# A change to a kernel

A Trainium2 kernel in raw Bass. Each change is traced through the code before it is run; then its result is given, and at the end why.

## The inputs

From the reference program:

~~~python
kernel_name = 'mk_perceiver_d1_seqx_r4_2daf17'
~~~

The reference program's inputs, by name, type and shape:

~~~text
x: float32 [64, 32, 256]
ctx_1024: float32 [64, 257, 256]
L0_xattn_Wq: float32 [256, 256]
L0_xattn_bq: float32 [256]
L0_xattn_Wk: float32 [256, 256]
L0_xattn_bk: float32 [256]
L0_xattn_Wv: float32 [256, 256]
L0_xattn_bv: float32 [256]
L0_xattn_Wr: float32 [256, 256]
L0_xattn_br: float32 [256]
L0_attn_W_q: float32 [32, 256]
L0_attn_W_k: float32 [32, 256]
L0_attn_gain: float32 [256]
L0_attn_bias: float32 [256]
L0_attn_log_mix: float32 []
L0_attn_log_scale: float32 []
L0_ffn_Wr: float32 [256, 8]
L0_ffn_W1: float32 [8, 256, 1024]
L0_ffn_b1: float32 [8, 1024]
L0_ffn_W2: float32 [8, 1024, 256]
L0_ffn_b2: float32 [8, 256]
~~~

## The kernel

This version passes the check below. Parts that the changes do not touch are left out, as marked.

~~~python
from contextlib import ExitStack
import numpy as np
import concourse.bass as bass
from concourse import mybir
F32 = mybir.dt.float32
BF16 = mybir.dt.bfloat16
I32 = mybir.dt.int32
ALU = mybir.AluOpType
ACT = mybir.ActivationFunctionType
AX = mybir.AxisListType
B, T, D, C = 64, 32, 256, 257
P = 128
DC = D // P
TOK = B * T
NG = TOK // P
BG = P // T
CF = C - 1
CC = CF // P
E, F = 8, 1024
FC = F // P
H = 32
NBLK = TOK // P + E - 1
VALUES = 6
TOP = 8
EPS = 1e-5
INV_2PI = float(1.0 / (2.0 * np.pi))
TWO_PI = 6.283185
ROUND = float(3 << 22)
LOWEST = -3.4028234663852886e38
PICKED = 3.0e38
UNPICKED = -1.0e9
OUTSIDE = -3.0e38
STAGES = 5
PEELED = 6
def at_least(eng, sem, count):
    if not isinstance(count, int) or count > 0:
        eng.wait_ge(sem, count)
def settle(eng, sem):
    eng.wait_ge(sem, 1)
def in_register(eng, count):
    return count if isinstance(count, int) else eng.to_reg(count)
def upto(value, most):
    return min(value, most) if isinstance(value, int) else value
def groups(k, parity, behind):
    g = 2 * k + parity - behind
    if isinstance(g, int) and not 0 <= g < NG:
        return None
    return g, (parity - behind) % 2, k + (parity - behind) // 2
def run_steps(eng, step):
    for s in range(PEELED):
        step(s // 2, s % 2)
    with eng.Fori(0, (NG - 2 - PEELED) // 4) as i:
        for k in (PEELED // 2 + 2 * i, PEELED // 2 + 2 * i + 1):
            step(k, 0)
            step(k, 1)
    for s in range(NG - 2, NG + STAGES - 1):
        step(s // 2, s % 2)
def run_blocks(eng, step):
    for j in range(2):
        step(j, j, 0)
    with eng.Fori(1, (NBLK - 3) // 2) as k:
        step(2 * k, 0, k)
        step(2 * k + 1, 1, k)
    for j in range(NBLK - 3, NBLK):
        step(j, j % 2, j // 2)
def perceiver_layer(nc, a, out):
    ctx = ExitStack()
    with ctx:
        def sb(name, shape, dt=F32):
            return ctx.enter_context(nc.sbuf_tensor(name, shape, dt))
        def ps(name):
            return ctx.enter_context(nc.psum_tensor(name, [P, 512], F32))
        def sem(name):
            return ctx.enter_context(nc.semaphore(name))
        xn3_dram = nc.dram_tensor("normal_tokens", [TOK, D], F32, kind="Internal").ap()
        x2_dram = nc.dram_tensor("residual_tokens", [TOK, D], F32, kind="Internal").ap()
        X = sb("X", [P, NG, D])
        XF = sb("XF", [P, 2 * F + 8 * D])
# ... lines 79 to 83 left out
        def room(n):
            used[0] += n
            assert used[0] <= E * FC * D
            return W2[:, used[0] - n:used[0]]
        ctx_rows = [room(BG * CC * D).rearrange("p (j c d) -> p j c d", j=BG, c=CC) for _ in range(2)]
        ctx_T = room(DC * BG * CF).rearrange("p (c n) -> p c n", c=DC)
        khat = [room(DC * BG * C).rearrange("p (r j n) -> p r j n", r=DC, j=BG) for _ in range(2)]
        turns = [room(512) for _ in range(2)]
        frac = [room(512) for _ in range(2)]
        bias_rows = room(F + D)
        ctx_last = sb("ctx_last", [P, 2, D])
        ident = sb("ident", [P, P])
        tri = sb("tri", [P, P], BF16)
        ones = sb("ones", [P, P], BF16)
        causal = sb("causal", [P, P])
        pickable = sb("pickable", [P, P])
        unpicked = sb("unpicked", [P, P])
        minus_half = sb("minus_half", [P, 1])
        Wk, WkT, Wr = (room(DC * D).rearrange("p (c n) -> p c n", c=DC) for _ in range(3))
        Wkr = sb("Wkr", [P, DC, D])
        Wq = sb("Wq", [P, DC, D])
        Wv = sb("Wv", [P, DC, D])
        bq = sb("bq", [P, DC])
        bk = sb("bk", [P, DC])
        br = sb("br", [P, DC])
        bkr = sb("bkr", [P, DC])
        bv = sb("bv", [P, D])
        Wqk = sb("Wqk", [2 * H, D])
        WqkT = sb("WqkT", [P, DC, 2 * H])
        Wroute = sb("Wroute", [P, DC, E])
        gain = spare[:, 0:D]
        gbias = sb("gbias", [P, D])
        gain_msg = sb("gain_msg", [P, D])
        gain_self = sb("gain_self", [P, D])
        logs = sb("logs", [P, 2])
        sc = sb("sc", [P, 12])
        b_parts = sb("b_parts", [P, F + D], BF16)
        last_rows = spare[0:B, D:2 * D]
        last_T, last_turns, last_frac = (spare[:, 2 * D + i * P:2 * D + (i + 1) * P].rearrange("p (c n) -> p c n", c=DC)
                                         for i in range(3))
        khat_last = sb("khat_last", [P, DC, B])
        st1, st2, st3 = (sb(f"st{i}", [P, 6]) for i in (1, 2, 3))
        mv1, mv2, mv3 = (sb(f"mv{i}", [P, 2]) for i in (1, 2, 3))
        ve1, ve2, ve3 = (sb(f"ve{i}", [P, 1]) for i in (1, 2, 3))
        rs1, rs2, rs3 = (sb(f"rs{i}", [P, 1]) for i in (1, 2, 3))
        xn = sb("xn", [P, 2, D])
        xn3 = sb("xn3", [P, 2, D])
        xnT = sb("xnT", [P, DC, P])
        qT = sb("qT", [P, DC, P])
        nmaxA = sb("nmaxA", [P, 1])
        sumA = sb("sumA", [P, 1])
        rsumA = sb("rsumA", [P, 1])
        probs = sb("probs", [P, C])
        probsT = sb("probsT", [P, CC, P])
        o_norm = sb("o_norm", [P, D])
        o_T = sb("o_T", [P, DC, P])
        h = sb("h", [P, 2, D])
        hg = sb("hg", [P, 2, D])
        hT = sb("hT", [P, DC, P])
        qB = sb("qB", [H, P])
        kB = sb("kB", [H, P])
        simm = sb("simm", [P, P])
        top8 = sb("top8", [P, TOP])
        marked = sb("marked", [P, P])
        pick = sb("pick", [P, P], I32)
        scoreB = sb("scoreB", [P, 2, P])
        nmaxB = sb("nmaxB", [P, 2])
        expB = sb("expB", [P, P])
        sumB = sb("sumB", [P, 1])
        rsumB = sb("rsumB", [P, 1])
        att = sb("att", [P, P])
        attT = sb("attT", [P, P])
        y_msg = sb("y_msg", [P, D])
        y = sb("y", [P, D])
        gel = sb("gel", [P, D])
        xn3T = sb("xn3T", [P, DC, P])
        logits = sb("logits", [P, NG, E])
        rt = [t.rearrange("p (g e) -> p g e", g=NG) for t in (y_msg[:, 0:P], y_msg[:, P:2 * P], y[:, 0:P])]
        onehot = sb("onehot", [P, NG, E], BF16)
        per_token = sb("per_token", [P, 3, NG])
        p_max = sb("p_max", [P, NG])
        routed = hg[:].rearrange("p b n -> p (b n)")
        at = np.cumsum([0, 2 * NG, NG, NG, NG, VALUES * NBLK, 2 * NBLK]).tolist()
# ... lines 167 to 184 left out
        blk_i = sb("blk_i", [P, NBLK], I32)
        blk = sb("blk", [P, NBLK])
        past = gel[:, 0:NBLK * E].rearrange("p (n e) -> p n e", n=NBLK)
        expert = sb("expert", [P, NBLK])
        expert_i = sb("expert_i", [P, NBLK], I32)
        row_i = XF[:, 0:P].bitcast(I32)
        lane_i = XF[:, P:2 * P].bitcast(I32)
        few_i = XF[:, 2 * P:2 * P + 2 * NG + 1].bitcast(I32)
        in_lane = XF[:, 0:NG * P // 2].bitcast(BF16).rearrange("p (g n) -> p g n", g=NG)
        in_blk = XF[:, F:F + NG * VALUES * NBLK // 2].bitcast(BF16).rearrange("p (g v n) -> p g v n", g=NG, v=VALUES)
        row_e = sb("row_e", [P, P])
        f_sel = simm[:].bitcast(BF16).rearrange("p (b n) -> p b n", b=2)
        f_h = XF[:, 0:F]
        f_hT = XF[:, F:2 * F]
        f_in, f_inT, f_out, f_x2 = (XF[:, 2 * F + 2 * i * D:2 * F + 2 * (i + 1) * D].rearrange("p (b n) -> p b n", b=2)
                                    for i in range(4))
        pT = [ps("pT0"), ps("pT1")]
        pK = [ps("pK0"), ps("pK1")]
        b4, b5, b6, b7 = ps("b4"), ps("b5"), ps("b6"), ps("b7")
        p_score = b4[:, 0:C]
        p_pT = b4[:, 0:CF]
        p_oT = b4[:, 0:D]
        p_xnT = b5[:, 0:D]
        p_sim = b5[:, 0:P]
        p_scoreB = b5[:, 0:P]
        p_msg = b5[:, 0:D]
        p_hT = b6[:, 0:D]
        p_qk = b6[0:2 * H, 0:P]
        p_q = b6[:, 0:D]
        p_a = b6[:, 0:D]
        p_o = b7[:, 0:D]
        p_xn3T = b7[:, 0:D]
        p_route = b7[:, 0:E]
        p_in = (b6[:, 0:D], b7[:, 0:D])
        p_out = (b4[:, 0:D], b5[:, 0:D])
        names = """consts wk_ld wqk_ld w_ld x_ld xrest_ld last_ld bias_ld logs_ld w1_ld w2_ld
            wkT_tr wkT_cp wkr_mm wkr_cp wqkT_tr wqkT_cp bkr_mm bkr_sum bkr_cp lastT_tr lastT_cp lastK_mm
            last_turn last_whole last_fr khat_last_r scal_act scal_dve gains bias_split
            ctxT_tr ctxT0_cp ctxT1_cp kproj turns_r whole_r frac_r khat_r klast_r
            st1_r mv1_r ve1_r rs1_r xn_r xb_r xnT_tr xnT_cp qproj q_r
            scoresA nmaxA_r probsA rsumA_r last_r pT_tr pT_cp pv o_r oT_tr oT_cp aproj x1_r
            st2_r mv2_r ve2_r rs2_r h_r hg_m hg_r hT_tr hT_cp sim_mm qk_mm qk_cp
            simm_r top_r marked_r pick_r base_r scoreB_mm selected nmaxB_r
            probsB rsumB_r att_r attT_cp msg_mm ymsg_r y_r gelu_r x2_r
            st3_r mv3_r ve3_r rs3_r xn3_r xn3T_tr xn3T_cp route_mm logits_r
            route route_exp rank_mm in_blk_r in_lane_r in_values_r slot_mm token_r expert_r in_at_r x2_at_r out_at_r
            f_sel_r f_inT_tr f_inT_cp f_h_mm f_gelu f_hT_tr f_hT0_cp f_hT1_cp f_y_mm f_y_cp""".split()
        S = {n: sem(n) for n in names}
        ctx_ld = [sem("ctx_ld0"), sem("ctx_ld1")]
        last_row_ld = [sem("last_row_ld0"), sem("last_row_ld1")]
        f_in_ld = [sem("f_in_ld0"), sem("f_in_ld1")]
        f_y_st = [sem("f_y_st0"), sem("f_y_st1")]
        f_x2_ld = [sem("f_x2_ld0"), sem("f_x2_ld1")]
        kept = [sem("kept0"), sem("kept1")]
        block = ctx.enter_context(nc.Block())
        CTX_LOADS = CC
        W_LOADS = 7
        made_at = {}
        x_v = a["x"].rearrange("(g j) t d -> (j t) g d", j=BG)
        out_v = out.rearrange("b t d -> (b t) d")
        c_in = a["ctx_1024"]
        def col(v):
            return v.rearrange("(c p) -> p c", p=P)
        def rows(w):
            return w.rearrange("(c p) n -> p c n", p=P)
        def group_of(t, g):
            return t[:, bass.ds(g, 1), :].rearrange("p o d -> p (o d)")
        @block.gpsimd
        def _(pool):
            n = [0]
            def made(ins):
                n[0] += 1
                ins.then_inc(S["consts"], 1)
                pool.wait_ge(S["consts"], n[0])
            def keep(t, pattern, base, mult, cmp, fill):
                made(pool.affine_select(t, t, pattern, cmp, fill, base=base, channel_multiplier=mult))
            def rstd(g, mv, ve, rs, mv_r, ve_r, rs_r):
                count = in_register(pool, g + 1)
                settle(pool, S["consts"])
                pool.wait_ge(S[mv_r], count)
                pool.tensor_scalar(ve[:], mv[:, 1:2], EPS, None, ALU.add).then_inc(S[ve_r], 1)
                pool.wait_ge(S[ve_r], g + 1)
                pool.tensor_tensor(rs[:], ve[:], minus_half[:], ALU.pow).then_inc(S[rs_r], 1)
            def add_bv(g):
                pool.wait_ge(S["xn_r"], g + 1)
                pool.tensor_tensor(group_of(X, g), group_of(X, g), bv[:], ALU.add).then_inc(S["xb_r"], 1)
            made(pool.memset(ident[:], 0.0))
            keep(ident[:], [[-1, P]], 0, 1, ALU.not_equal, 1.0)
            made_at["ident"] = n[0]
            made(pool.memset(minus_half[:], -0.5))
            made(pool.memset(bias_rows, 0.0))
            made_at["bias_rows"] = n[0]
            rstd(0, mv1, ve1, rs1, "mv1_r", "ve1_r", "rs1_r")
            made(pool.memset(ones[:], 1.0))
            made(pool.memset(tri[:], 1.0))
            keep(tri[:], [[1, P]], 0, -1, ALU.is_gt, 0.0)
            made(pool.iota(order_i[:], [[-1, E]], base=E, channel_multiplier=0))
            made(pool.tensor_copy(order_w[:], order_i[:]))
            made(pool.iota(blk_i[:], [[1, NBLK]], base=0, channel_multiplier=0))
            made(pool.tensor_copy(blk[:], blk_i[:]))
            made(pool.memset(one8[:], 1.0))
            for q in range(0, P, 32):
                made(pool.iota(row_i[q:q + 32, :], [[0, P]], base=0, channel_multiplier=1))
            made(pool.tensor_copy(row_e[:], row_i))
            made(pool.iota(lane_i, [[1, P]], base=0, channel_multiplier=0))
            made(pool.tensor_copy(lane, lane_i))
            made(pool.iota(few_i[:, 0:NG], [[1, NG]], base=0, channel_multiplier=0))
            made(pool.tensor_copy(values[:, :, 0], few_i[:, 0:NG]))
            made(pool.iota(few_i[:, NG:2 * NG], [[0, NG]], base=0, channel_multiplier=1))
            made(pool.tensor_copy(values[:, :, 1], few_i[:, NG:2 * NG]))
            made(pool.memset(values[:, :, 2], 1.0))
            made(pool.iota(few_i[:, 2 * NG:], [[0, 1]], base=2 * TOK, channel_multiplier=1))
            made(pool.tensor_copy(pad_row[:], few_i[:, 2 * NG:]))
            made_at["routing"] = n[0]
            pool.wait_ge(S["w_ld"], 16 * W_LOADS)
            add_bv(0)
            def late_constants():
                pool.wait_ge(S["scal_dve"], 3)
                pool.tensor_scalar(gain_msg[:], gain, sc[:, 3:4], None, ALU.mult).then_inc(S["gains"], 1)
                pool.tensor_scalar(gain_self[:], gain, sc[:, 2:3], None, ALU.mult).then_inc(S["gains"], 1)
                for t, start, fill in ((causal, 0.0, LOWEST), (pickable, PICKED, 1.0), (unpicked, UNPICKED, OUTSIDE)):
                    v = t[:].rearrange("p (j n) -> p j n", j=BG)
                    made(pool.memset(t[:], start))
                    keep(v, [[-T, BG], [0, T]], 0, 1, ALU.is_ge, fill)
                    keep(v, [[T, BG], [0, T]], T - 1, -1, ALU.is_ge, fill)
                    if t is not unpicked:
                        keep(v, [[-T, BG], [-1, T]], 0, 1, ALU.is_gt, fill)
                made_at["masks"] = n[0]
                pool.wait_ge(S["gains"], 2)
            def step(k, parity):
                now, one, two, three, four, coming = (groups(k, parity, n) for n in (0, 1, 2, 3, 4, -1))
                if now:
                    g, b, _ = now
                    if isinstance(g, int) and g == 0:
                        pool.wait_ge(S["khat_last_r"], 1)
                    settle(pool, S["consts"])
                    at_least(pool, S["scoresA"], g - 1)
                    pool.tensor_copy(khat[b][:, :, :, CF], khat_last[:, :, bass.ds(g * BG, BG)]
                                     ).then_inc(S["klast_r"], 1)
                if two:
                    rstd(two[0], mv2, ve2, rs2, "mv2_r", "ve2_r", "rs2_r")
                if two:
                    g, b, _ = two
                    count = in_register(pool, g - 1)
                    settle(pool, S["consts"])
                    at_least(pool, S["probsB"], count)
                    pool.tensor_copy(scoreB[:, b, :], unpicked[:]).then_inc(S["base_r"], 1)
                if coming:
                    rstd(coming[0], mv1, ve1, rs1, "mv1_r", "ve1_r", "rs1_r")
                if one:
                    g, b, q = one
                    counts = [in_register(pool, n) for n in (g + 1, 16 * BG * (q + 1))]
                    settle(pool, S["consts"])
                    at_least(pool, S["oT_tr"], g)
                    pool.wait_ge(last_row_ld[b], counts[1])
# ... lines 340 to 346 left out
                if two:
                    g, b, _ = two
                    pool.wait_ge(S["h_r"], g + 1)
                    at_least(pool, S["y_r"], g - 1)
                    pool.tensor_tensor(hg[:, b, :], h[:, b, :], gain_self[:], ALU.mult).then_inc(S["hg_m"], 1)
                    pool.wait_ge(S["hg_m"], g + 1)
                    pool.tensor_tensor(hg[:, b, :], hg[:, b, :], gbias[:], ALU.add).then_inc(S["hg_r"], 1)
                if isinstance(k, int) and 2 * k + parity == 0:
                    late_constants()
            run_steps(pool, step)
# ... lines 357 to 363 left out
            def next_in(j, b):
                count = in_register(pool, j - 1)
                settle(pool, S["consts"])
                at_least(pool, S["f_inT_tr"], count)
                pool.tensor_copy(in_at[:, b:b + 1], token_i[:, 0, bass.ds(j, 1)]).then_inc(S["in_at_r"], 1)
                count = in_register(pool, j + 1)
                settle(pool, S["consts"])
                pool.wait_ge(S["in_at_r"], count)
                pool.indirect_dma_start(f_in[:, b, :], None, xn3_dram,
                                        bass.IndirectOffsetOnAxis(ap=in_at[:, b:b + 1], axis=0)
                                        ).then_inc(f_in_ld[b], 16)
            def next_x2(j, b):
                count = in_register(pool, j - 1)
                settle(pool, S["consts"])
                at_least(pool, S["f_y_cp"], count)
                pool.tensor_copy(x2_at[:, b:b + 1], token_i[:, 0, bass.ds(j, 1)]).then_inc(S["x2_at_r"], 1)
                count = in_register(pool, j + 1)
                settle(pool, S["consts"])
                pool.wait_ge(S["x2_at_r"], count)
                pool.indirect_dma_start(f_x2[:, b, :], None, x2_dram,
                                        bass.IndirectOffsetOnAxis(ap=x2_at[:, b:b + 1], axis=0)
                                        ).then_inc(f_x2_ld[b], 16)
            def store(j, b):
                count = in_register(pool, j + 1)
                settle(pool, S["consts"])
                pool.wait_ge(S["f_y_cp"], count)
                pool.tensor_copy(out_at[:, b:b + 1], token_i[:, 1, bass.ds(j, 1)]).then_inc(S["out_at_r"], 1)
                count = in_register(pool, j + 1)
                settle(pool, S["consts"])
                pool.wait_ge(S["out_at_r"], count)
                pool.indirect_dma_start(out_v, bass.IndirectOffsetOnAxis(ap=out_at[:, b:b + 1], axis=0),
                                        f_out[:, b, :], None, bounds_check=TOK - 1, oob_is_err=False
                                        ).then_inc(f_y_st[b], 16)
            def block_io(j, b, k):
                more = not isinstance(j, int)
                if more or j + 2 < NBLK:
                    next_in(j + 2, b)
                if more or j > 0:
                    store(j - 1, 1 - b)
                    if more or j + 1 < NBLK:
                        next_x2(j + 1, 1 - b)
# ... lines 405 to 417 left out
        def _(sp):
            def load_ctx(g, b):
                for i in range(CC):
                    sp.dma_start(ctx_rows[b][:, :, i, :],
                                 c_in[bass.ds(g * BG, BG), i * P:(i + 1) * P, :].rearrange("j p d -> p j d")
                                 ).then_inc(ctx_ld[b], 16)
            def load_last(g, b):
                for j in range(BG):
                    sp.dma_start(ctx_last[j * T:(j + 1) * T, b, :],
                                 c_in[bass.ds(g * BG + j, 1), CF, :].to_broadcast([T, D])).then_inc(last_row_ld[b], 16)
# ... lines 428 to 435 left out
            sp.dma_start(X[:, 2:NG, :], x_v[:, 2:NG, :]).then_inc(S["xrest_ld"], 16)
            sp.wait_ge(S["consts"], made_at["bias_rows"])
            for i in range(3):
                at = slice(32 * i, 32 * i + E)
                sp.dma_start(bias_rows[at, 0:F], a["L0_ffn_b1"]).then_inc(S["bias_ld"], 16)
                sp.dma_start(bias_rows[at, F:F + D], a["L0_ffn_b2"]).then_inc(S["bias_ld"], 16)
            def load_w1(e):
                sp.dma_start(W1[:, bass.ds(e, 1)].rearrange("p e c f -> p (e c) f"),
                             a["L0_ffn_W1"][bass.ds(e, 1)].rearrange("e (c p) f -> p (e c) f", p=P)
                             ).then_inc(S["w1_ld"], 16)
            def keep(g, b):
                sp.wait_ge(S["xn3_r"], g + 1)
                sp.dma_start(xn3_dram[bass.ds(g * P, P), :], xn3[:, b, :]).then_inc(kept[b], 16)
                sp.dma_start(x2_dram[bass.ds(g * P, P), :], group_of(X, g)).then_inc(kept[b], 16)
            def next_group(g, b):
                sp.wait_ge(S["pv"], g - 1)
                load_ctx(g, b)
                sp.wait_ge(S["last_r"], g - 1)
                load_last(g, b)
                if not isinstance(g, int) or g >= 5:
                    keep(g - 5, 1 - b)
            for g in range(2, PEELED):
# ... lines 458 to 475 left out
        def _(v):
            def stats(g, st, st_r):
                v.bn_stats(st[:], group_of(X, g)).then_inc(S[st_r], 1)
            def moments(g, st, mv, st_r, mv_r):
                count = in_register(v, g + 1)
                settle(v, S["consts"])
                v.wait_ge(S[st_r], count)
                v.bn_aggr(mv[:], st[:]).then_inc(S[mv_r], 1)
            def normal(g, dst, mv, rs, rs_r, done):
                v.wait_ge(S[rs_r], g + 1)
                v.tensor_scalar(dst, group_of(X, g), mv[:, 0:1], rs[:, 0:1], ALU.subtract, ALU.mult
                                ).then_inc(S[done], 1)
            def stats_x(g):
                if isinstance(g, int) and g in (0, 2):
                    v.wait_ge(S["x_ld" if g == 0 else "xrest_ld"], 16)
                settle(v, S["consts"])
                at_least(v, S["rs1_r"], g)
                stats(g, st1, "st1_r")
            def normal_x(g, b):
                at_least(v, S["xnT_tr"], g - 1)
                normal(g, xn[:, b, :], mv1, rs1, "rs1_r", "xn_r")
            v.wait_ge(S["wkT_tr"], 1)
            v.tensor_copy(WkT.rearrange("p c n -> p (c n)"), pT[0][:]).then_inc(S["wkT_cp"], 1)
            stats_x(0)
            moments(0, st1, mv1, "st1_r", "mv1_r")
            v.wait_ge(S["wkr_mm"], 1)
            v.tensor_scalar(Wkr[:].rearrange("p c n -> p (c n)"), pK[0][:], INV_2PI, None, ALU.mult
                            ).then_inc(S["wkr_cp"], 1)
            v.wait_ge(S["bkr_mm"], 1)
            v.tensor_tensor(bkr[:], b4[:, 0:DC], br[:], ALU.add).then_inc(S["bkr_sum"], 1)
            v.wait_ge(S["bkr_sum"], 1)
            v.tensor_scalar(bkr[:], bkr[:], INV_2PI, 0.25, ALU.mult, ALU.add).then_inc(S["bkr_cp"], 1)
            v.wait_ge(S["wqkT_tr"], 1)
            v.tensor_copy(WqkT[:].rearrange("p c n -> p (c n)"), b5[:, 0:DC * 2 * H]).then_inc(S["wqkT_cp"], 1)
            v.wait_ge(S["lastT_tr"], 1)
            v.tensor_copy(last_T.rearrange("p c n -> p (c n)"), b7[:, 0:DC * B]).then_inc(S["lastT_cp"], 1)
            normal_x(0, 0)
            v.wait_ge(S["lastK_mm"], 1)
            v.wait_ge(S["bkr_cp"], 1)
            for r in range(DC):
                v.tensor_scalar(last_turns[:, r, :], b6[:, r * B:(r + 1) * B], bkr[:, r:r + 1], None, ALU.add
                                ).then_inc(S["last_turn"], 1)
            v.wait_ge(S["last_turn"], 2)
            v.tensor_scalar(last_frac, last_turns, ROUND, ROUND, ALU.add, ALU.subtract
                            ).then_inc(S["last_whole"], 1)
            v.wait_ge(S["last_whole"], 1)
            v.tensor_tensor(last_frac, last_turns, last_frac, ALU.subtract).then_inc(S["last_fr"], 1)
            v.wait_ge(S["scal_act"], 1)
            v.tensor_scalar(sc[:, 1:2], sc[:, 0:1], 1.0, None, ALU.add).then_inc(S["scal_dve"], 1)
            v.wait_ge(S["scal_dve"], 1)
            v.reciprocal(sc[:, 2:3], sc[:, 1:2]).then_inc(S["scal_dve"], 1)
            v.wait_ge(S["scal_dve"], 2)
            v.tensor_scalar(sc[:, 3:4], sc[:, 2:3], -1.0, 1.0, ALU.mult, ALU.add).then_inc(S["scal_dve"], 1)
            v.tensor_scalar(sc[:, 8:9], logs[:, 1:2], 0.0, 0.01, ALU.max, ALU.add).then_inc(S["scal_dve"], 1)
            v.wait_ge(S["scal_act"], 4)
            v.wait_ge(S["scal_dve"], 4)
            v.tensor_tensor(sc[:, 9:10], sc[:, 7:8], sc[:, 8:9], ALU.add).then_inc(S["scal_dve"], 1)
            v.wait_ge(S["scal_dve"], 5)
            def whole(g, u):
                b = u % 2
                v.wait_ge(S["turns_r"], 4 * g + u + 1)
                at_least(v, S["khat_r"], 4 * g + u - 1)
                v.tensor_scalar(frac[b], turns[b], ROUND, ROUND, ALU.add, ALU.subtract).then_inc(S["whole_r"], 1)
            def fraction(g, u):
                b = u % 2
                v.wait_ge(S["whole_r"], 4 * g + u + 1)
                v.tensor_tensor(frac[b], turns[b], frac[b], ALU.subtract).then_inc(S["frac_r"], 1)
            def ctx_T_copy(g, half):
                v.wait_ge(S["ctxT_tr"], 4 * g + 2 * half + 1)
                at_least(v, S["kproj"], 4 * g + 2 * half - 2)
                v.tensor_copy(ctx_T[:, 0, half * 512:(half + 1) * 512], pT[0][:]).then_inc(S["ctxT0_cp"], 1)
            def split_biases(third):
                def part(rows, n):
                    v.tensor_copy(b_parts[rows, :], bias_rows[rows, :]).then_inc(S["bias_split"], 1)
                    v.wait_ge(S["bias_split"], n)
                def rest(rows, n):
                    v.tensor_tensor(bias_rows[rows, :], bias_rows[rows, :], b_parts[rows, :], ALU.subtract
                                    ).then_inc(S["bias_split"], 1)
                    v.wait_ge(S["bias_split"], n)
# ... lines 555 to 564 left out
            def step(k, parity):
# ... lines 566 to 568 left out
                if two:
                    g, b, _ = two
                    settle(v, S["consts"])
                    v.wait_ge(S["x1_r"], g + 1)
                    at_least(v, S["rs2_r"], g)
                    stats(g, st2, "st2_r")
                if now:
                    g, b, _ = now
# ... lines 577 to 579 left out
                if two:
                    moments(two[0], st2, mv2, "st2_r", "mv2_r")
                if four:
                    g, b, _ = four
                    v.wait_ge(S["ymsg_r"], g + 1)
                    v.wait_ge(S["hg_r"], g + 1)
                    at_least(v, S["gelu_r"], g)
                    v.tensor_tensor(y[:], y_msg[:], hg[:, b, :], ALU.add).then_inc(S["y_r"], 1)
# ... lines 588 to 591 left out
                if two:
                    g, b, _ = two
                    at_least(v, S["msg_mm"], g - 1)
                    at_least(v, S["hg_m"], g - 1)
                    normal(g, h[:, b, :], mv2, rs2, "rs2_r", "h_r")
                if three:
                    g, b, _ = three
# ... lines 599 to 613 left out
                if coming:
                    normal_x(coming[0], coming[1])
                if isinstance(k, int) and 1 <= 2 * k + parity <= 3:
                    split_biases(2 * k + parity - 1)
                if four:
# ... lines 619 to 633 left out
                if two:
                    g, b, _ = two
                    if isinstance(g, int) and g == 0:
                        v.wait_ge(S["consts"], made_at["masks"])
                    v.wait_ge(S["sim_mm"], g + 1)
                    v.tensor_tensor(simm[:], p_sim, causal[:], ALU.add).then_inc(S["simm_r"], 1)
                if now:
                    whole(now[0], 0)
                if two:
                    g, b, _ = two
                    settle(v, S["consts"])
                    v.wait_ge(S["simm_r"], g + 1)
                    v.max(top8[:], simm[:]).then_inc(S["top_r"], 1)
                if now:
# ... lines 648 to 715 left out
            def then(ins):
                n[0] += 1
                ins.then_inc(S["route"], 1)
                v.wait_ge(S["route"], n[0])
            def per_group(t):
                return t.rearrange("p (g o) -> p g o", o=1).to_broadcast([P, NG, E])
            def per_expert(t):
                return t.rearrange("p (o e) -> p o e", o=1).to_broadcast([P, NG, E])
            v.wait_ge(S["consts"], made_at["routing"])
            v.wait_ge(S["logits_r"], NG)
            then(v.tensor_reduce(per_token[:, 0, :], logits[:], AX.X, ALU.max))
# ... lines 727 to 760 left out
            def each_blk(t, gs):
                return t[:, gs].rearrange("p (g o) -> p g o", o=1).to_broadcast([P, NG // 2, NBLK])
# ... lines 763 to 778 left out
            v.wait_ge(S["slot_mm"], 1)
            then(v.tensor_copy(by_slot.rearrange("p v n -> p (v n)"), b6[:, 0:VALUES * NBLK]))
            then(v.scalar_tensor_tensor(token[:, 0, :], by_slot[:, 0, :], float(P), by_slot[:, 1, :],
                                        ALU.mult, ALU.add))
# ... lines 783 to 789 left out
            def select(j, b):
                v.tensor_scalar(f_sel[:, b, :], row_e[:], expert[:, bass.ds(j, 1)], None, ALU.is_equal
                                ).then_inc(S["f_sel_r"], 1)
            def in_T(j, b):
                v.wait_ge(S["f_inT_tr"], j + 1)
                at_least(v, S["f_h_mm"], 2 * (j - 1))
                v.tensor_copy(f_inT[:, b, :], p_in[b]
                              ).then_inc(S["f_inT_cp"], 1)
            def expert_block(j, b, k):
                v.wait_ge(S["f_hT_tr"], 2 * j + 1)
                at_least(v, S["f_y_mm"], j)
                v.tensor_copy(f_hT[:, 0:512], pT[0][:]).then_inc(S["f_hT0_cp"], 1)
                if not isinstance(j, int) or j + 2 < NBLK:
                    in_T(j + 2, b)
                v.wait_ge(S["f_y_mm"], j + 1)
                v.wait_ge(f_x2_ld[b], 16 * (k + 1))
                at_least(v, f_y_st[b], 16 * k)
                v.scalar_tensor_tensor(f_out[:, b, :], p_out[b], p_slot[:, bass.ds(j, 1)], f_x2[:, b, :],
                                       ALU.mult, ALU.add).then_inc(S["f_y_cp"], 1)
                if not isinstance(j, int) or j + 2 < NBLK:
                    select(j + 2, b)
            v.wait_ge(S["expert_r"], 1)
# ... lines 812 to 817 left out
        def _(act):
# ... lines 819 to 841 left out
            def ctx_T_copy(g, half):
                act.wait_ge(S["ctxT_tr"], 4 * g + 2 * half + 2)
                at_least(act, S["kproj"], 4 * g + 2 * half - 2)
                act.copy(ctx_T[:, 1, half * 512:(half + 1) * 512], pT[1][:]).then_inc(S["ctxT1_cp"], 1)
            def turn(g, u):
                r = u % 2
                act.wait_ge(S["kproj"], 4 * g + u + 1)
                at_least(act, S["frac_r"], 4 * g + u - 1)
                act.activation(turns[r], pK[r][:], ACT.Identity, bias=bkr[:, r:r + 1]).then_inc(S["turns_r"], 1)
            def sine(g, b, u):
                half, r = u // 2, u % 2
                act.wait_ge(S["frac_r"], 4 * g + u + 1)
                at_least(act, S["scoresA"], g - 1)
                act.activation(khat[b][:, r, 2 * half:2 * half + 2, 0:CF], frac[r].rearrange("p (j n) -> p j n", j=2),
                               ACT.Sin, scale=TWO_PI).then_inc(S["khat_r"], 1)
            act.wait_ge(S["bkr_cp"], 1)
            def step(k, parity):
# ... lines 859 to 861 left out
                if three:
                    g, b, _ = three
                    act.wait_ge(S["nmaxB_r"], g + 1)
                    at_least(act, S["att_r"], g)
                    act.activation(expB[:], scoreB[:, b, :], ACT.Exp, bias=nmaxB[:, b:b + 1], accum_out=sumB[:]
                                   ).then_inc(S["probsB"], 1)
                if one:
                    g, b, _ = one
                    act.wait_ge(S["nmaxA_r"], g + 1)
                    at_least(act, S["pT_tr"], g)
                    at_least(act, S["last_r"], g)
                    at_least(act, S["rsumA_r"], g)
                    act.activation(probs[:], p_score, ACT.Exp, bias=nmaxA[:, 0:1], accum_out=sumA[:]
                                   ).then_inc(S["probsA"], 1)
                def gelu_y():
                    g, b, _ = four
                    act.wait_ge(S["y_r"], g + 1)
                    at_least(act, S["x2_r"], g)
                    act.activation(gel[:], y[:], ACT.Gelu).then_inc(S["gelu_r"], 1)
                if four and now:
                    gelu_y()
                if two:
                    g, b, _ = two
                    act.wait_ge(S["hT_tr"], g + 1)
                    at_least(act, S["qk_mm"], g)
                    act.copy(hT[:].rearrange("p c n -> p (c n)"), p_hT).then_inc(S["hT_cp"], 1)
                if four and not now:
                    gelu_y()
                if now:
                    turn(now[0], 0)
                    turn(now[0], 1)
                if two:
                    g, b, _ = two
                    act.wait_ge(S["qk_mm"], g + 1)
                    at_least(act, S["scoreB_mm"], g)
                    act.mul(qB[:], p_qk[0:H, :], float(H ** -0.5)).then_inc(S["qk_cp"], 1)
                    act.copy(kB[:], p_qk[H:2 * H, :]).then_inc(S["qk_cp"], 1)
                if now:
                    g, b, _ = now
                    sine(g, b, 0)
                    ctx_T_copy(g, 1)
                    sine(g, b, 1)
                    if isinstance(g, int) and g == 0:
                        act.wait_ge(S["w_ld"], 16 * W_LOADS)
                    act.wait_ge(S["qproj"], g + 1)
                    at_least(act, S["scoresA"], g)
                    for c in range(DC):
                        act.activation(qT[:, c, :], p_q[:, c * P:(c + 1) * P], ACT.Identity, bias=bq[:, c:c + 1]
                                       ).then_inc(S["q_r"], 1)
                    turn(g, 2)
                    turn(g, 3)
                if four:
                    g, b, _ = four
                    act.wait_ge(S["xn3T_tr"], g + 1)
                    at_least(act, S["route_mm"], g)
                    act.copy(xn3T[:].rearrange("p c n -> p (c n)"), p_xn3T).then_inc(S["xn3T_cp"], 1)
                if now:
                    g, b, _ = now
                    sine(g, b, 2)
                    sine(g, b, 3)
            run_steps(act, step)
            act.wait_ge(S["route"], made_at["route_sub"])
            act.activation(rt[1], rt[0], ACT.Exp).then_inc(S["route_exp"], 1)
            def gelus(j):
                at_least(act, S["f_hT_tr"], 2 * j)
                for i in range(2):
                    act.wait_ge(S["f_h_mm"], 2 * j + i + 1)
                    act.activation(f_h[:, i * 512:(i + 1) * 512], pK[i][:], ACT.Gelu).then_inc(S["f_gelu"], 1)
            def expert_block(j, b, k):
                act.wait_ge(S["f_hT_tr"], 2 * j + 2)
                at_least(act, S["f_y_mm"], j)
                act.copy(f_hT[:, 512:1024], pT[1][:]).then_inc(S["f_hT1_cp"], 1)
                if not isinstance(j, int) or j + 1 < NBLK:
                    gelus(j + 1)
            gelus(0)
            run_blocks(act, expert_block)
        @block.tensor
        def _(pe):
            def transposed(dst, src, done=None):
                k = src.shape[0]
                ins = pe.transpose(dst, src, ident[0:k, 0:k])
                if done:
                    ins.then_inc(S[done], 1)
            pe.wait_ge(S["consts"], made_at["ident"])
            pe.wait_ge(S["wk_ld"], 64)
            for ec in range(DC):
# ... lines 948 to 951 left out
            for dc in range(DC):
                for ec in range(DC):
                    mm = pe.matmul(pK[0][:, dc * D:(dc + 1) * D], WkT[:, ec, dc * P:(dc + 1) * P], Wr[:, ec, :],
                                   start=ec == 0, stop=ec == DC - 1)
            mm.then_inc(S["wkr_mm"], 1)
            for r in range(DC):
                for ec in range(DC):
                    mm = pe.matmul(b4[:, r:r + 1], Wr[:, ec, r * P:(r + 1) * P], bk[:, ec:ec + 1],
                                   start=ec == 0, stop=ec == DC - 1)
            mm.then_inc(S["bkr_mm"], 1)
            pe.wait_ge(S["wqk_ld"], 32)
            for c in range(DC):
                transposed(b5[:, c * 2 * H:(c + 1) * 2 * H], Wqk[:, c * P:(c + 1) * P],
                           "wqkT_tr" if c == DC - 1 else None)
            pe.wait_ge(S["last_ld"], 16)
# ... lines 967 to 971 left out
            for r in range(DC):
                for c in range(DC):
                    mm = pe.matmul(b6[:, r * B:(r + 1) * B], Wkr[:, c, r * P:(r + 1) * P], last_T[:, c, :],
                                   start=c == 0, stop=c == DC - 1)
            mm.then_inc(S["lastK_mm"], 1)
            pe.wait_ge(S["bkr_cp"], 1)
            pe.wait_ge(S["wqkT_cp"], 1)
            pe.wait_ge(S["last_turn"], 2)
            def ctx_transposes(g, b, q, half):
                pe.wait_ge(ctx_ld[b], 16 * CTX_LOADS * (q + 1))
                for c in range(DC):
                    at_least(pe, S["ctxT0_cp" if c == 0 else "ctxT1_cp"], 2 * g + half)
                    for i in range(4):
                        src = ctx_rows[b][:, 2 * half + i // 2, i % 2, c * P:(c + 1) * P]
                        transposed(pT[c][:, i * P:(i + 1) * P], src, "ctxT_tr" if i == 3 else None)
            def ctx_project(g, half, r):
                pe.wait_ge(S["ctxT0_cp"], 2 * g + half + 1)
                pe.wait_ge(S["ctxT1_cp"], 2 * g + half + 1)
                at_least(pe, S["turns_r"], 4 * g + 2 * half + r - 1)
                for c in range(DC):
                    mm = pe.matmul(pK[r][:], Wkr[:, c, r * P:(r + 1) * P],
                                   ctx_T[:, c, half * 512:(half + 1) * 512], start=c == 0, stop=c == DC - 1)
                mm.then_inc(S["kproj"], 1)
            def step(k, parity):
                now, one, two, three, four = (groups(k, parity, n) for n in (0, 1, 2, 3, 4))
# ... lines 997 to 1005 left out
                if one:
# ... lines 1007 to 1011 left out
                    for r in range(DC):
                        for j in range(BG):
                            mm = pe.matmul(p_score[j * T:(j + 1) * T, :], qT[:, r, j * T:(j + 1) * T],
                                           khat[b][:, r, j, :], start=r == 0, stop=r == DC - 1,
                                           skip_group_check=True)
                    mm.then_inc(S["scoresA"], 1)
                if now:
                    ctx_project(now[0], 0, 0)
                if two:
                    g, b, _ = two
                    pe.wait_ge(S["h_r"], g + 1)
                    pe.wait_ge(S["x1_r"], g + 1)
                    for c in range(DC):
                        transposed(p_hT[:, c * P:(c + 1) * P], h[:, b, c * P:(c + 1) * P],
                                   "hT_tr" if c == DC - 1 else None)
                if now:
                    ctx_project(now[0], 0, 1)
                if one:
                    g, b, _ = one
                    pe.wait_ge(S["probsA"], g + 1)
                    for c in range(CC):
                        transposed(p_pT[:, c * P:(c + 1) * P], probs[:, c * P:(c + 1) * P],
                                   "pT_tr" if c == CC - 1 else None)
                if two:
                    g, b, _ = two
                    pe.wait_ge(S["hT_cp"], g + 1)
                    at_least(pe, S["xnT_cp"], upto(g + 3, NG))
                    at_least(pe, S["ymsg_r"], g - 1)
                    for c in range(DC):
                        mm = pe.matmul(p_sim, hT[:, c, :], hT[:, c, :], start=c == 0, stop=c == DC - 1)
                    mm.then_inc(S["sim_mm"], 1)
                    for c in range(DC):
                        mm = pe.matmul(p_qk, WqkT[:, c, :], hT[:, c, :], start=c == 0, stop=c == DC - 1)
                    mm.then_inc(S["qk_mm"], 1)
                if now:
                    g, b, q = now
                    ctx_transposes(g, b, q, 1)
                if one:
                    g, b, _ = one
                    pe.wait_ge(S["pT_cp"], g + 1)
                    at_least(pe, S["o_r"], g)
                    at_least(pe, S["logits_r"], g - 3)
                    for c in range(CC):
                        for j in range(BG):
                            mm = pe.matmul(p_o[j * T:(j + 1) * T, :], probsT[:, c, j * T:(j + 1) * T],
                                           ctx_rows[b][:, j, c, :], start=c == 0, stop=c == CC - 1,
                                           skip_group_check=True)
                    mm.then_inc(S["pv"], 1)
                if two:
                    g, b, _ = two
                    pe.wait_ge(S["qk_cp"], 2 * g + 2)
                    pe.wait_ge(S["simm_r"], g + 1)
                    pe.matmul(p_scoreB, qB[:], kB[:], start=True, stop=True).then_inc(S["scoreB_mm"], 1)
                if now:
                    g, b, _ = now
                    if isinstance(g, int) and g == 0:
                        pe.wait_ge(S["w_ld"], 16 * W_LOADS)
                    pe.wait_ge(S["xnT_cp"], g + 1)
                    at_least(pe, S["qk_cp"], 2 * g - 2)
                    at_least(pe, S["x1_r"], g - 1)
                    for r in range(DC):
                        for c in range(DC):
                            mm = pe.matmul(p_q[:, r * P:(r + 1) * P], Wq[:, c, r * P:(r + 1) * P], xnT[:, c, :],
                                           start=c == 0, stop=c == DC - 1)
                    mm.then_inc(S["qproj"], 1)
                    ctx_project(g, 1, 0)
                if one:
# ... lines 1079 to 1098 left out
                if one:
                    g, b, _ = one
                    pe.wait_ge(S["oT_cp"], g + 1)
                    at_least(pe, S["q_r"], upto(2 * g + 4, 2 * NG))
                    at_least(pe, S["qk_cp"], 2 * g)
                    for c in range(DC):
                        mm = pe.matmul(p_a, o_T[:, c, :], Wv[:, c, :], start=c == 0, stop=c == DC - 1)
                    mm.then_inc(S["aproj"], 1)
                if four:
                    g, b, _ = four
                    pe.wait_ge(S["xn3T_cp"], g + 1)
                    for c in range(DC):
                        mm = pe.matmul(p_route, xn3T[:, c, :], Wroute[:, c, :], start=c == 0, stop=c == DC - 1)
                    mm.then_inc(S["route_mm"], 1)
            run_steps(pe, step)
            pe.wait_ge(S["route"], made_at["onehot"])
            pe.matmul(b6[:, 0:NG * E], tri[:], onehot[:].rearrange("p g e -> p (g e)"), start=True, stop=False,
                      skip_group_check=True)
            for g in range(NG - 1):
                later = NG - 1 - g
                pe.matmul(b6[:, (g + 1) * E:NG * E], ones[:],
                          onehot[:, g:g + 1, :].to_broadcast([P, later, E]), start=False, stop=g == NG - 2,
                          skip_group_check=True)
            pe.matmul(b7[:, 0:E], ones[:], cnt[:], start=True, stop=True).then_inc(S["rank_mm"], 1)
            for g in range(NG):
                if g % (NG // 2) == 0:
                    pe.wait_ge(S["in_lane_r"], 1 + g // (NG // 2))
                    pe.wait_ge(S["in_values_r"], (VALUES - 1) * (1 + g // (NG // 2)))
                mm = pe.matmul(b6[:, 0:VALUES * NBLK], in_lane[:, g, :],
                               in_blk[:, g].rearrange("p v n -> p (v n)"), start=g == 0, stop=g == NG - 1)
            mm.then_inc(S["slot_mm"], 1)
            def in_T(j, b, k):
                pe.wait_ge(f_in_ld[b], 16 * (k + 1))
                if isinstance(j, int) and j == 0:
                    pe.wait_ge(S["expert_r"], 1)
                at_least(pe, S["f_inT_cp"], j - 1)
                for c in range(DC):
                    transposed(p_in[b][:, c * P:(c + 1) * P], f_in[:, b, c * P:(c + 1) * P],
                               "f_inT_tr" if c == DC - 1 else None)
            def expert_of(j):
                return pe.value_load(expert_i[0:1, bass.ds(j, 1)], min_val=0, max_val=E - 1)
            def up(j, b, e):
                pe.wait_ge(S["f_inT_cp"], j + 1)
                pe.wait_ge(S["f_sel_r"], j + 1)
                for i in range(2):
                    at_least(pe, S["f_gelu"], 2 * (j - 1) + i + 1)
                    pe.matmul(pK[i][:], f_sel[:, b, :], b_parts[:, i * 512:(i + 1) * 512], start=True, stop=False)
                    for c in range(DC):
                        mm = pe.matmul(pK[i][:], f_inT[:, b, c * P:(c + 1) * P],
                                       W1[:, bass.ds(e, 1), c, i * 512:(i + 1) * 512].rearrange("p o n -> p (o n)"),
                                       start=False, stop=c == DC - 1)
                    mm.then_inc(S["f_h_mm"], 1)
            def expert_block(j, b, k):
                more = not isinstance(j, int)
                e = expert_of(j)
                if more or j + 1 < NBLK:
# ... lines 1155 to 1173 left out
                for c in range(FC):
                    mm = pe.matmul(acc, f_hT[:, c * P:(c + 1) * P],
                                   w2[:, bass.ds(e, 1), c, :].rearrange("p o n -> p (o n)"),
                                   start=False, stop=c == FC - 1)
                mm.then_inc(S["f_y_mm"], 1)
            in_T(0, 0, 0)
            in_T(1, 1, 0)
# ... lines 1181 to 1184 left out
_INS = ["x", "ctx_1024", "L0_xattn_Wq", "L0_xattn_bq", "L0_xattn_Wk", "L0_xattn_bk", "L0_xattn_Wv", "L0_xattn_bv",
        "L0_xattn_Wr", "L0_xattn_br", "L0_attn_W_q", "L0_attn_W_k", "L0_attn_gain", "L0_attn_bias",
        "L0_attn_log_mix", "L0_attn_log_scale", "L0_ffn_Wr", "L0_ffn_W1", "L0_ffn_b1", "L0_ffn_W2", "L0_ffn_b2"]
def kernel(**inputs):
# ... lines 1189 to 1194 left out
    for name in _INS:
# ... lines 1196 to 1199 left out
        args[name] = nc.dram_tensor(f"in_{name}_dram", v.shape, _mybir.dt.from_np(v.dtype), kind="ExternalInput").ap()
    o = nc.dram_tensor("out_0_dram", (B, T, D), F32, kind="ExternalOutput").ap()
# ... lines 1202 to 1205 left out
~~~

## The check

Each version is built for the chip and then run in the instruction-level simulator with its race detector on. The run must end, and the outputs must be finite and agree with the reference within bounds. A version can fail by a data race, a semaphore race, a deadlock, NaN or inf, wrong values, a read of memory that it has not written, or a refusal by the build. The simulator fills memory that was never written with NaN and refuses most reads of bytes that still belong to an earlier tile. The race detector takes semaphore waits and drains, with what follows from them, as order. Queue order serves between TensorE's matmuls and transposes, except in the row-tile case below; on another engine it does not order a compute instruction's write after an earlier compute instruction's read, whatever the distance. It also counts as data races, when nothing orders them, two engines on one PSUM bank and 32-partition quadrant, reads included; two matmuls from different row tiles of one tiling mode into one bank and quadrant; and two Pool instructions in which different Q7 cores both read or both write the same 16 partitions, the cores being counted from each operand's start partition. A wait on an engine's compute instruction covers its earlier compute instructions. Most reads of SBUF or PSUM bytes last written under another tensor's name are refused, padding included.

## Change 1, to the kernel above

~~~diff
--- before.py
+++ after.py
@@ -109,7 +109,6 @@
         bkr = sb("bkr", [P, DC])
         bv = sb("bv", [P, D])
         Wqk = sb("Wqk", [2 * H, D])
-        WqkT = sb("WqkT", [P, DC, 2 * H])
         Wroute = sb("Wroute", [P, DC, E])
         gain = spare[:, 0:D]
         gbias = sb("gbias", [P, D])
@@ -139,7 +138,9 @@
         o_T = sb("o_T", [P, DC, P])
         h = sb("h", [P, 2, D])
         hg = sb("hg", [P, 2, D])
-        hT = sb("hT", [P, DC, P])
+        hT_W = sb("hT_W", [P, DC, P + 2 * H])
+        hT, WqkT = hT_W[:, :, 0:P], hT_W[:, :, P:P + 2 * H]
+        qk_rows = sb("qk_rows", [P, P])
         qB = sb("qB", [H, P])
         kB = sb("kB", [H, P])
         simm = sb("simm", [P, P])
@@ -206,10 +207,12 @@
         p_oT = b4[:, 0:D]
         p_xnT = b5[:, 0:D]
         p_sim = b5[:, 0:P]
+        p_qk_rows = b5[:, P:P + 2 * H]
+        p_sim_qk = b5[:, 0:P + 2 * H]
         p_scoreB = b5[:, 0:P]
         p_msg = b5[:, 0:D]
         p_hT = b6[:, 0:D]
-        p_qk = b6[0:2 * H, 0:P]
+        p_qk = b6[:, 0:P]
         p_q = b6[:, 0:D]
         p_a = b6[:, 0:D]
         p_o = b7[:, 0:D]
@@ -223,7 +226,7 @@
             ctxT_tr ctxT0_cp ctxT1_cp kproj turns_r whole_r frac_r khat_r klast_r
             st1_r mv1_r ve1_r rs1_r xn_r xb_r xnT_tr xnT_cp qproj q_r
             scoresA nmaxA_r probsA rsumA_r last_r pT_tr pT_cp pv o_r oT_tr oT_cp aproj x1_r
-            st2_r mv2_r ve2_r rs2_r h_r hg_m hg_r hT_tr hT_cp sim_mm qk_mm qk_cp
+            st2_r mv2_r ve2_r rs2_r h_r hg_m hg_r hT_tr hT_cp sim_mm qk_rows_cp qkT_tr qk_cp
             simm_r top_r marked_r pick_r base_r scoreB_mm selected nmaxB_r
             probsB rsumB_r att_r attT_cp msg_mm ymsg_r y_r gelu_r x2_r
             st3_r mv3_r ve3_r rs3_r xn3_r xn3T_tr xn3T_cp route_mm logits_r
@@ -276,6 +279,7 @@
             made_at["bias_rows"] = n[0]
             rstd(0, mv1, ve1, rs1, "mv1_r", "ve1_r", "rs1_r")
             made(pool.memset(ones[:], 1.0))
+            made(pool.memset(qk_rows[:], 0.0))
             made(pool.memset(tri[:], 1.0))
             keep(tri[:], [[1, P]], 0, -1, ALU.is_gt, 0.0)
             made(pool.iota(order_i[:], [[-1, E]], base=E, channel_multiplier=0))
@@ -506,7 +510,7 @@
             v.wait_ge(S["bkr_sum"], 1)
             v.tensor_scalar(bkr[:], bkr[:], INV_2PI, 0.25, ALU.mult, ALU.add).then_inc(S["bkr_cp"], 1)
             v.wait_ge(S["wqkT_tr"], 1)
-            v.tensor_copy(WqkT[:].rearrange("p c n -> p (c n)"), b5[:, 0:DC * 2 * H]).then_inc(S["wqkT_cp"], 1)
+            v.tensor_copy(WqkT, b5[:, 0:DC * 2 * H].rearrange("p (c n) -> p c n", c=DC)).then_inc(S["wqkT_cp"], 1)
             v.wait_ge(S["lastT_tr"], 1)
             v.tensor_copy(last_T.rearrange("p c n -> p (c n)"), b7[:, 0:DC * B]).then_inc(S["lastT_cp"], 1)
             normal_x(0, 0)
@@ -883,16 +887,22 @@
                 if two:
                     g, b, _ = two
                     act.wait_ge(S["hT_tr"], g + 1)
-                    at_least(act, S["qk_mm"], g)
-                    act.copy(hT[:].rearrange("p c n -> p (c n)"), p_hT).then_inc(S["hT_cp"], 1)
+                    at_least(act, S["sim_mm"], g)
+                    act.copy(hT, p_hT.rearrange("p (c n) -> p c n", c=DC)).then_inc(S["hT_cp"], 1)
                 if four and not now:
                     gelu_y()
                 if now:
                     turn(now[0], 0)
+                if two:
+                    g, b, _ = two
+                    act.wait_ge(S["sim_mm"], g + 1)
+                    at_least(act, S["qkT_tr"], g)
+                    act.copy(qk_rows[:, 0:2 * H], p_qk_rows).then_inc(S["qk_rows_cp"], 1)
+                if now:
                     turn(now[0], 1)
                 if two:
                     g, b, _ = two
-                    act.wait_ge(S["qk_mm"], g + 1)
+                    act.wait_ge(S["qkT_tr"], g + 1)
                     at_least(act, S["scoreB_mm"], g)
                     act.mul(qB[:], p_qk[0:H, :], float(H ** -0.5)).then_inc(S["qk_cp"], 1)
                     act.copy(kB[:], p_qk[H:2 * H, :]).then_inc(S["qk_cp"], 1)
@@ -1038,14 +1048,17 @@
                     at_least(pe, S["xnT_cp"], upto(g + 3, NG))
                     at_least(pe, S["ymsg_r"], g - 1)
                     for c in range(DC):
-                        mm = pe.matmul(p_sim, hT[:, c, :], hT[:, c, :], start=c == 0, stop=c == DC - 1)
+                        mm = pe.matmul(p_sim_qk, hT[:, c, :], hT_W[:, c, :], start=c == 0, stop=c == DC - 1)
                     mm.then_inc(S["sim_mm"], 1)
-                    for c in range(DC):
-                        mm = pe.matmul(p_qk, WqkT[:, c, :], hT[:, c, :], start=c == 0, stop=c == DC - 1)
-                    mm.then_inc(S["qk_mm"], 1)
                 if now:
                     g, b, q = now
                     ctx_transposes(g, b, q, 1)
+                if two:
+                    g, b, _ = two
+                    if isinstance(g, int) and g == 0:
+                        pe.wait_ge(S["consts"], made_at["routing"])
+                    pe.wait_ge(S["qk_rows_cp"], g + 1)
+                    transposed(p_qk, qk_rows[:], "qkT_tr")
                 if one:
                     g, b, _ = one
                     pe.wait_ge(S["pT_cp"], g + 1)
~~~

### Trace

1. Hunks in order.
- `WqkT` is removed as its own tensor.
- `hT_W` [128, 2, 192] is added, with `hT` = columns 0:128 and `WqkT` = columns 128:192. `qk_rows` [128, 128] is added.
- PSUM views: `p_qk_rows` = b5[:, 128:192], `p_sim_qk` = b5[:, 0:192], and `p_qk` becomes b6[:, 0:128] on all partitions.
- Semaphore `qk_mm` is replaced by `qk_rows_cp` and `qkT_tr`.
- Pool memsets `qk_rows` to 0, one more `consts` increment.
- The DVE copy into `WqkT` uses a 3-D view.
- ACT: the `hT` copy waits on `sim_mm` g. A new `act.copy(qk_rows[:, 0:2 * H], p_qk_rows)` reads b5. The `qB`/`kB` pair waits on `qkT_tr`.
- PE: one matmul group goes into `p_sim_qk`, the `p_qk` matmuls are removed, and a transpose of `qk_rows` into b6 is added.

2. Is the arithmetic the same? `matmul(p_sim_qk, hT[:, c, :], hT_W[:, c, :])` gives lhsT.T @ rhs: rows are tokens, columns 0:128 are h·hᵀ, columns 128:192 are h·Wqkᵀ. The old `p_qk` was Wqk·hᵀ, [64, 128]. Transposing `qk_rows` [128 tokens, 128] puts q in rows 0:32, k in rows 32:64 and zeros in rows 64:128. `p_qk[0:H, :]` and `p_qk[H:2 * H, :]` therefore pick the same values as before.

3. Legality and space. The output is 192 fp32 columns, inside one bank of 512. The moving operand is a contiguous run of 192 fp32 in SBUF. The copies have matching shapes, [128, 2, 64] on DVE and [128, 2, 128] on ACT. ScalarE may read PSUM. `hT_W` takes 1536 bytes per partition, the same as 1024 + 512 before. `qk_rows` adds 512 bytes, and the total cannot be formed from the printed lines. The semaphore count grows by one.

4. Who writes the new names first? `WqkT` is written under `hT_W` by DVE, and PE passes `pe.wait_ge(S["wqkT_cp"], 1)` before its steps. `hT` is written by ACT and PE waits `hT_cp` g+1. All 192 columns of both chunks are written before the first matmul. `qk_rows` columns 64:128 come from the memset, which sits before `made_at["routing"] = n[0]`. PE waits on that count at g == 0. `made_at` is read from `n[0]`, so the extra increment shifts every later count consistently.

5. The memset against ACT's first write of `qk_rows[:, 0:64]`: is that write-after-write ordered? ACT waits `sim_mm` 1, which follows `hT_cp` 1, `hT_tr` 1, `h_r` 1. `h_r` comes from `normal`, which waits `rs2_r` 1. Pool issues that in `step`, after the memset's own `pool.wait_ge(S["consts"], n[0])`. The chain of waits orders the memset first.

6. Removed wait `at_least(act, S["qk_mm"], g)`. It protected `hT` from being overwritten while read. The only readers of `hT` are now the `sim_mm` matmuls, and `sim_mm` g covers group g−1: for g = 0 it is skipped, for g = 7 it is 7, for g = 15 it is 15. `qk_rows` reuse: the copy for g waits `qkT_tr` g, the transpose of g−1. Both counts rise once per group and end at 16.

7. Bank b6 with the new transpose. The previous user is ACT's read of `p_hT` (`hT_cp` g+1), which PE waited for before the sim matmuls. The next writer is the `p_q` projection for group g+2, which waits `qk_cp` 2(g+2)−2 = 2g+2. That is both ACT reads of group g: 2 for g = 0, and 28 for g = 13, the last group with a `now`. `p_a` for group g+1 waits `qk_cp` 2(g+1), the same count. The transpose now covers quadrants 2 and 3, which these waits also cover. b6 stays ordered.

8. Can the new waits form a cycle? PE order in a step: sim, `ctx_transposes(.., 1)`, wait `qk_rows_cp`, transpose, pv, scoreB. ACT order: `hT` copy, `turn(0)`, `qk_rows` copy, `turn(1)`, `qB`/`kB`, `ctx_T_copy(g, 1)`. `turn(0)` needs `kproj` 4g+1, issued by PE before the sim matmuls. The `qk_rows` copy needs `sim_mm`, also earlier on PE. `ctx_transposes` half 1 needs `ctxT1_cp` 2g+1, the half-0 copy, whose ACT call lies in lines left out of `step`; the call `ctx_project(now[0], 0, 0)` already waits for that count ahead of the sim matmuls. So PE reaches its new wait only after what ACT's copy needs. `qB` needs `qkT_tr`, which needs `qk_rows_cp`. No cycle shows in the printed lines.

9. Later writers of b5. `p_scoreB` waits `qk_cp` 2g+2 and `simm_r` g+1. `qk_cp` follows `qkT_tr` g+1, which follows `qk_rows_cp` g+1, so ACT's read of b5 ends before PE writes b5 again. The next sim group follows in PE order. Writers of `p_xnT` and `p_msg` lie in lines left out.

10. Concurrent readers of b5. Before the change only DVE read it after the sim matmuls:
`v.wait_ge(S["sim_mm"], g + 1)`
`v.tensor_tensor(simm[:], p_sim, causal[:], ALU.add).then_inc(S["simm_r"], 1)`
Now ACT also reads it:
`act.wait_ge(S["sim_mm"], g + 1)`
`act.copy(qk_rows[:, 0:2 * H], p_qk_rows)`
Both cover partitions 0:128 of bank b5, at columns 0:128 and 128:192. The Trainium skill, "PSUM — Partial Sum Buffer", states that a ScalarE read and a VectorE read on one bank and quadrant collide, even at disjoint columns. The check counts this as a data race, reads included.

11. Does any wait order the two reads for g = 0 (step 2)? ACT's waits before the copy include `sim_mm` 1, `qkT_tr` 0 (skipped), and in `turn(2, 0)` `kproj` 9 and `frac_r` 7. `frac_r` 7 is `fraction(1, 2)`, from the previous step. On DVE the `simm` add comes before `whole(now[0], 0)` of this step, so that count does not cover it. `kproj` 9 is issued on PE before the sim matmuls, which themselves precede `simm_r` 1. No ACT wait before the copy reaches `simm_r` g+1.

12. The other direction. DVE waits `consts` (masks) and `sim_mm` 1 before the add. No printed DVE line waits on `qk_rows_cp`, and the diff adds none. Left-out DVE waits before the add are unchanged. They would have to follow an ACT instruction at or after the copy, such as the `turns_r` of `turn(now[0], 1)`, `qk_cp` or `probsA` of the next step. `whole(now, 0)`, the first `turns_r` wait of the step, comes after the add. `qk_cp` feeds `scoreB_mm`, which itself waits on `simm_r`. Nothing printed puts the add after the copy. The same holds for g = 7 and g = 15, where both engines are released by the same `sim_mm` count.

13. Weighing. Values, shapes, first writes, b6 and the wait graph close in steps 2 to 9. Steps 10 to 12 leave the ScalarE read of `p_qk_rows` and the VectorE read of `p_sim` on bank b5, in all four quadrants, with no semaphore between them. This lack of order holds on every schedule and is first met at group 0. The forecast is a data race from a PSUM bank conflict on b5. An overflow of SBUF from the 512 added bytes is a smaller possibility that would be met earlier, at build.

Verdict before the run: it fails with a data race (chance of passing: 4 in 100).

### Result

The version failed with a data race.

~~~text
PsumBankConflict: PSUM bank conflict (core 0): DVE READ(b5) and the earlier Activation READ(b5) both use PSUM bank 5, partitions 0-31, and nothing orders them: the earlier instruction is Activation instruction #49 and engine DVE is only synchronized with Activation instructions through #47.
Prior Instruction I-2990 : ACT TensorCopy wait:S[sim_mm]>=1 out=[dt.float32@qk_rows_set:[[128, 128], [1, 64]]] in=[dt.float32@b5_set+128:[[512, 128], [1, 64]]]  update:S[qk_rows_cp]++1
Current Instruction I-1271 : DVE TensorTensor wait:S[sim_mm]>=1 out=[dt.float32@simm_set:[[128, 128], [1, 128]]] in=[dt.float32@b5_set:[[512, 128], [1, 128]], dt.float32@causal_set:[[128, 128], [1, 128]]] op=AluOpType.add  update:S[simm_r]++1
~~~

## Trying a fix

Step 10 found this fault, and steps 11 and 12 the missing order. The message's I-1271 is the DVE add into simm at sim_mm 1; I-2990, Activation instruction #49, is the copy into qk_rows from b5+128. DVE is synchronized only through #47.

~~~diff
--- before.py
+++ after.py
@@ -641,4 +641,5 @@
                         v.wait_ge(S["consts"], made_at["masks"])
                     v.wait_ge(S["sim_mm"], g + 1)
+                    v.wait_ge(S["qk_rows_cp"], g + 1)
                     v.tensor_tensor(simm[:], p_sim, causal[:], ALU.add).then_inc(S["simm_r"], 1)
                 if now:
~~~

The add now starts after the copy of its own group, and simm_r covers both reads of b5. Before sim_mm g+1, ACT has already passed the previous step's sines, so turn(0) finds frac_r 4g-1 met; y_r precedes the add on DVE. The copy therefore needs nothing behind the new wait. Each count rises once per group on one engine. A second fault in left-out lines remains possible but unlikely. Chance of passing: 88 in 100.

The patched version passed the check.

The run confirms that the new wait orders the two reads of b5 and brings no deadlock in the simulator; the patched version was not run on a chip. It cures the fault: the add of each group now also waits for the copy and for what ScalarE does before it, such as `turn(now[0], 0)`. The forecast's "Each count rises once per group" holds for `qk_rows_cp` and `simm_r`, but `frac_r` rises four times per group. It also leaves out `kproj` 4g+1, which `turn(0)` waits for and which PE issues before the sim matmuls. In that count and in `frac_r` 4g-1, g is the group of `now`, two ahead of the group of the copy.

## Why change 1 failed

The rule that decides the case comes from the Trainium skill, "PSUM — Partial Sum Buffer": two engines on one bank and quadrant collide, reads and disjoint columns included. Before the change the `simm` add was safe because ScalarE's reads at that stage went to `p_qk` in b6. A chip would be harmed too: that page reports `PSUM_COLLISION` and mostly wrong data when such reads overlap in time.

The trace in hindsight. Steps 10 to 12 decided it, and they hold. Step 8 rested on the unprinted ScalarE call of the half-0 `ctx_T_copy`, step 9 on the unprinted writers of `p_xnT` and `p_msg`, and steps 11 and 12 on the left-out `fraction` calls and VectorE waits; the message confirms that none of these ordered the two reads. The SBUF doubt over the 512 bytes of `qk_rows` is settled, because the build accepted the kernel. The patched version adds one wait and keeps everything that steps 2 to 9 traced, and the simulator found no fault there.

To carry over. When a change brings a second engine to a PSUM bank, list every read and write of that bank by 32-partition quadrant, and check that waits order the accesses of different engines to the same quadrant. For two readers, both waiting on the producer's count is not enough, even at disjoint columns.
